# A change to a kernel

A Trainium2 kernel in raw Bass. Each change is traced through the code before it is run; then its result is given, and at the end why.

## The inputs

The reference program's inputs, by name, type and shape:

~~~text
dense_ctx: float32 [1024, 16]
ids: int32 [1024, 32]
tbl_0: float32 [1000, 16]
tbl_1: float32 [1000, 16]
tbl_2: float32 [1000, 16]
tbl_3: float32 [1250, 16]
tbl_4: float32 [12500, 16]
tbl_5: float32 [125000, 16]
tbl_6: float32 [125000, 16]
tbl_7: float32 [1250, 16]
tbl_8: float32 [1000, 16]
tbl_9: float32 [1250, 16]
tbl_10: float32 [1250, 16]
tbl_11: float32 [125000, 16]
tbl_12: float32 [1000, 16]
tbl_13: float32 [1000, 16]
tbl_14: float32 [12500, 16]
tbl_15: float32 [125000, 16]
tbl_16: float32 [12500, 16]
tbl_17: float32 [125000, 16]
tbl_18: float32 [125000, 16]
tbl_19: float32 [12500, 16]
tbl_20: float32 [1250, 16]
tbl_21: float32 [1000, 16]
tbl_22: float32 [125000, 16]
tbl_23: float32 [1000, 16]
tbl_24: float32 [1000, 16]
tbl_25: float32 [12500, 16]
tbl_26: float32 [1250, 16]
tbl_27: float32 [1000, 16]
tbl_28: float32 [12500, 16]
tbl_29: float32 [1000, 16]
tbl_30: float32 [1000, 16]
tbl_31: float32 [1000, 16]
W_top1: float32 [208, 512]
b_top1: float32 [512]
W_top2: float32 [512, 256]
b_top2: float32 [256]
W_top3: float32 [256, 1]
L0_rec_W0: float32 [32, 32, 64]
L0_rec_W1: float32 [32, 64, 64]
L0_rec_W2: float32 [32, 64, 64]
~~~

## The kernel

This version passes the check below. Lines that stand in the diff are not repeated here, as marked.

~~~python
import concourse.bass as bass
from concourse import mybir
# ... lines 3 to 36 stand in the diff
    if layer == 2:
# ... lines 38 to 72 stand in the diff
    with ExitStack() as ctx:
        def sb(name, shape, dt=fp32):
            return ctx.enter_context(nc.sbuf_tensor(name, shape, dt))
        def ps(name, shape):
            return ctx.enter_context(nc.psum_tensor(name, shape, fp32))
# ... lines 78 to 86 stand in the diff
        first = sb("first", [P, N])
        prod = sb("prod", [P, RING, N])
        prod_pool = sb("prod_pool", [P, POOL_SLOTS, N])
        square = sb("square", [M, N])
        x1_pool = sb("x1_pool", [P, N])
        x2_pool = sb("x2_pool", [P, N])
        relu_out = [sb(f"relu_out{i}", [P, BLK]) for i in range(3)]
        z = sb("z", [P, 3, COLS])
        w_1 = sb("w_1", [P, G, K])
        w_1b = sb("w_1b", [P, G, K])
        w_sq = sb("w_sq", [M, K])
        w_2 = sb("w_2", [P, T, K])
        w_3 = sb("w_3", [P, T, K])
# ... lines 100 to 106 stand in the diff
        at = [0, 0]
        def room(i, n):
            at[i] += n
            assert at[i] <= (2 * G * N, RING * N)[i]
# ... lines 111 to 126 stand in the diff
        turned = sem("turned")
        scratch_in = [sem(f"scratch_in{i}") for i in range(2)]
        first_in = sem("first_in")
        tile_in = [sem(f"tile_in{t}") for t in range(G)]
        spread_in = [sem(f"spread_in{i}") for i in range(BUFFERS)]
        x0_ready = sem("x0_ready")
        prod_ready, prod_free = sem("prod_ready"), sem("prod_free")
        pool_ready, pool_free = sem("pool_ready"), sem("pool_free")
        square_ready, square_free = sem("square_ready"), sem("square_free")
        x_ready = [sem(f"x{l + 1}_ready") for l in range(2)]
        x_pool_ready = [sem(f"x{l + 1}_pool_ready") for l in range(2)]
        relu_ready = [sem(f"relu_ready{l}") for l in range(3)]
# ... lines 139 to 162 stand in the diff
            return (x1, x0)[g][:, t * BLK:(t + 1) * BLK]
        def to_y(g):
            return x2[0:1, g * BLK:(g + 1) * BLK]
        block = ctx.enter_context(nc.Block())
# ... lines 167 to 206 stand in the diff
                load_group(u + 1, 0)
                if u >= 1:
                    sp.wait_ge(prod_ready, made(3, u - 1, 3))
                load_group(u + 1, 1)
                sp.wait_ge(prod_ready, made(3, u, 0))
# ... lines 212 to 274 stand in the diff
                if layer < 3:
# ... lines 276 to 284 stand in the diff
                for i in range(len(steps_of(1, u))):
# ... lines 286 to 370 stand in the diff
            act.dma_start(w_2[:, :, :], w2).then_inc(weights_in, 16)
            act.dma_start(w_3[:, :, :], w3).then_inc(weights_in, 16)
# ... lines 373 to 394 stand in the diff
                    act.wait_ge(h1_mm, 2 * t + g + 1)
                    nc.scalar.activation(h_1[:, t, g, :], to_h1(t, g), ACT.Relu, bias=b_1[:, t:t + 1]).then_inc(h1_out, 1)
            for g in range(2):
                for t in range(H2 // P):
                    act.wait_ge(h2_mm, 2 * g + t + 1)
                    nc.scalar.activation(h_2[:, t, g, :], to_h2(t, g), ACT.Relu, bias=b_2[:, t:t + 1]).then_inc(h2_out, 1)
            for g in range(2):
                act.wait_ge(y_mm, g + 1)
# ... lines 403 to 438 stand in the diff
                        pe.wait_ge(prod_ready, made(number, u, i))
                        t, count = steps_of(number, u)[i]
# ... lines 441 to 457 stand in the diff
            for t in range(H1 // P):
# ... lines 459 to 469 stand in the diff
                pe.wait_ge(h1_out, 2 * (H1 // P - 1) + g + 1)
                for t in range(H2 // P):
                    for s in range(H1 // P):
                        last = nc.tensor.matmul(to_h2(t, g), w_top2[:, s, t * P:(t + 1) * P], h_1[:, s, g, :],
                                                start=s == 0, stop=s == H1 // P - 1)
                    last.then_inc(h2_mm, 1)
            for g in range(2):
                for s in range(H2 // P):
                    pe.wait_ge(h2_out, 2 * g + s + 1)
                    last = nc.tensor.matmul(to_y(g), w_top3[:, s:s + 1], h_2[:, s, g, :],
                                            start=s == 0, stop=s == H2 // P - 1)
                last.then_inc(y_mm, 1)
def kernel(**inputs):
    import numpy as np
    import concourse.bacc as bacc
    from concourse.bass_utils import run_bass_kernel_spmd
    nc = bacc.Bacc("TRN2", target_bir_lowering=False, num_devices=1)
    arrays = {}
    def give(name, a):
        arrays[name] = np.ascontiguousarray(a)
        return nc.dram_tensor(name, arrays[name].shape, mybir.dt.from_np(arrays[name].dtype),
# ... lines 491 to 497 stand in the diff
    field = (i[:, None] + 8 * r[:, None] + np.arange(T)) % M
    other = ((i + 4 * r - 1) % M)[:, None] + np.zeros(G, np.int64)
    mine = field[:, 0:G]
# ... lines 501 to 508 stand in the diff
            give("wt2", inputs["W_top2"]), give("bt2", inputs["b_top2"]),
            give("wt3", inputs["W_top3"])]
    out = nc.dram_tensor("y_out_dram", (B, 1), mybir.dt.float32, kind="ExternalOutput").ap()
    build(nc, *args, out)
    r = run_bass_kernel_spmd(nc, [arrays], core_ids=[0])
    return r.results[0]["y_out_dram"]
~~~

## The check

Each version is built for the chip and then run in the instruction-level simulator with its race detector on. The run must end, and the outputs must be finite and agree with the reference within bounds. A version can fail by a data race, a semaphore race, a deadlock, NaN or inf, wrong values, a read of memory that it has not written, or a refusal by the build. The simulator fills memory that was never written with NaN and refuses most reads of bytes that still belong to an earlier tile.

## Change 1, to the kernel above

~~~diff
--- before.py
+++ after.py
@@ -3,34 +3,49 @@
 from contextlib import ExitStack
 B, M, D, K = 1024, 32, 16, 64
 P = 128
-UNITS = 16
-S = B // UNITS
+S = 64
 N = S * D
 BLK = N // 2
 T = M * K // P
 G = 4
 GROUPS = T // G
-F = 2
-J = M // F
+J = 16
 ROWS = 3 * M
 RING = 12
 BUFFERS = 6
 H1, H2 = 512, 256
-COLS = UNITS * (S // 2)
+HALVES = 2
+UNITS = HALVES + (B - HALVES * S // 2) // S
+LAST = UNITS - 1
+FULL = (UNITS - HALVES) * S // 2
+COLS = FULL + HALVES * S // 2
 STEP = 4
 RUN = P // STEP
 BASE_ROW = M - 1
 POOL_SLOTS = 4
 AHEAD = 5
 MIDDLE = 11
+def half(u):
+    return u < HALVES
+def width(u):
+    return N // 2 if half(u) else N
+def fields(u):
+    return J // 2 if half(u) else J
+def copies(u, f):
+    return 3 if f * fields(u) < J else 2
+def stores(u):
+    return sum(copies(u, f) for f in range(4)) if half(u) else 8
+def z_at(u):
+    return FULL + u * S // 2 if half(u) else (u - HALVES) * S // 2
 def pool_tiles(layer, u):
-    return () if (layer, u) == (2, 0) else (5, 6, 7)
+    return () if (layer, u) in ((2, 0), (3, 0), (2, 1)) else (5, 6, 7)
 def steps_of(layer, u):
     if layer == 1:
         return ((0, 1), (1, 1), (2, 1), (3, 1)) if u == 0 else ((0, 4),)
+    second = 1 if pool_tiles(layer, u) else 4
     if layer == 2:
-        return (0, 2), (2, 2), (4, 4 if u == 0 else 1), (8, 4), (12, 2), (14, 2)
-    return (0, 4), (4, 1), (8, 4), (12, 4)
+        return (0, 2), (2, 2), (4, second), (8, 4), (12, 2), (14, 2)
+    return (0, 4), (4, second), (8, 4), (12, 4)
 def order_of(layer, u):
     if not pool_tiles(layer, u):
         return [("step", i) for i in range(len(steps_of(layer, u)))]
@@ -38,35 +53,55 @@
         return [("step", 0), ("step", 1), ("pool", 0), ("step", 2), ("pool", 1), ("pool", 2),
                 ("step", 3), ("step", 4), ("step", 5)]
     return [("step", 0), ("step", 1), ("pool", 0), ("pool", 1), ("step", 2), ("pool", 2), ("step", 3)]
-def stages():
-    yield 1, 0
-    for u in range(UNITS):
-        yield 2, u
-        if u + 1 < UNITS:
-            yield 1, u + 1
-        yield 3, u
+CUT = 2
+CUT_ORDER = ([("step", 0), ("step", 1), ("pool", 0), ("pool", 1), ("pool", 2)], [("step", 2), ("step", 3)])
+def sequence():
+    def every(layer, u):
+        return [(layer, u, i) for i in range(len(steps_of(layer, u)))]
+    yield from every(1, 0)
+    for u in range(LAST):
+        yield from every(2, u)
+        yield from every(1, u + 1)
+        if u + 1 < LAST:
+            yield from every(3, u)
+    yield from every(3, LAST - 1)[:CUT]
+    yield from every(2, LAST)
+    yield from every(3, LAST - 1)[CUT:]
+    yield from every(3, LAST)
 def places():
-    out, owner, at, made, number, pool = {}, [0] * RING, 0, 0, 0, {}
-    for layer, u in stages():
-        for i, (_, count) in enumerate(steps_of(layer, u)):
-            if at + count > RING:
-                at = 0
-            out[layer, u, i] = number, at, max(owner[at:at + count]), made + count
-            for k in range(count):
-                made += 1
-                owner[at + k] = made
-            at += count
-            number += 1
-        if layer > 1:
-            for i in range(len(pool_tiles(layer, u))):
-                pool[layer, u, i] = len(pool)
-    return out, pool
-PLACES, POOL_PLACES = places()
+    out, owner, at, made = {}, [0] * RING, 0, 0
+    for number, (layer, u, i) in enumerate(sequence()):
+        count = steps_of(layer, u)[i][1]
+        if at + count > RING:
+            at = 0
+        out[layer, u, i] = number, at, max(owner[at:at + count]), made + count
+        for k in range(count):
+            made += 1
+            owner[at + k] = made
+        at += count
+    return out
+def pool_places():
+    order = [(layer, u) for u in range(LAST - 1) for layer in (2, 3)]
+    order += [(2, LAST - 1), (3, LAST - 1), (2, LAST), (3, LAST)]
+    tiles = [(layer, u, i) for layer, u in order for i in range(len(pool_tiles(layer, u)))]
+    return {tile: k for k, tile in enumerate(tiles)}
+def banks():
+    order = [(1, 0)]
+    for u in range(LAST):
+        order += [(2, u), (1, u + 1), (3, u)]
+    order += [(2, LAST), (3, LAST)]
+    out, had = {}, {}
+    for n, stage in enumerate(order):
+        bank = out[2, LAST][0] if stage == (3, LAST) else n % 2
+        out[stage] = bank, had.get(bank)
+        had[bank] = stage
+    return out
+PLACES, POOL_PLACES, BANKS = places(), pool_places(), banks()
 def made(layer, u, i=-1):
     return PLACES[layer, u, i % len(steps_of(layer, u))][0] + 1
 def used(layer, u):
     return PLACES[layer, u, len(steps_of(layer, u)) - 1][3]
-def build(nc, ids, base, table, dense_t, w1a, w1b, wsq, w2, w3, wt1, bt1, wt2, bt2, wt3, out):
+def build(nc, ids0, ids, table, dense_t, w1a, w1b, wsq, w2, w3, wt1, bt1, wt2, bt2, wt3, out):
     fp32, i32 = mybir.dt.float32, mybir.dt.int32
     ALU = mybir.AluOpType
     ACT = mybir.ActivationFunctionType
@@ -78,9 +113,9 @@
         def sem(name):
             return ctx.enter_context(nc.semaphore(name))
         scratch = nc.dram_tensor("x0_scratch", (UNITS, ROWS, N), fp32, kind="Internal").ap()
-        ids_sb = sb("ids_sb", [P, UNITS, J], i32)
-        base_sb = sb("base_sb", [P, 1, J], i32)
-        idx = sb("idx", [P, UNITS, J], i32)
+        ids0_sb = sb("ids0_sb", [P, 2, J // 2], i32)
+        ids_sb = sb("ids_sb", [P, J // 2 + (UNITS - HALVES + 1) * J], i32)
+        idx = sb("idx", [P, J + (UNITS - HALVES) * J], i32)
         rows = [sb(f"rows{i}", [P, J * D]) for i in range(2)]
         xt = [sb(f"xt{i}", [P, S * D // 4]) for i in range(2)]
         spread = sb("spread", [P, BUFFERS, G, N])
@@ -100,7 +135,8 @@
         b_1 = sb("b_1", [P, H1 // P])
         b_2 = sb("b_2", [P, H2 // P])
         w_top3 = sb("w_top3", [P, H2 // P])
-        free = (GROUPS * (UNITS - 1) + GROUPS) % BUFFERS
+        warm = sb("warm", [1, 1])
+        free = (GROUPS * LAST + GROUPS) % BUFFERS
         assert free + 2 <= BUFFERS
         old = [spread[:, free:free + 2, :, :].rearrange("p g t n -> p (g t n)"),
                prod[:, :, :].rearrange("p t n -> p (t n)")]
@@ -111,16 +147,16 @@
             return old[i][:, at[i] - n:at[i]]
         w_top1 = room(0, 3 * H1).rearrange("p (l n) -> p l n", n=H1)
         w_dense = room(0, H1)
-        dense = room(0, COLS)
+        dense = room(0, BLK)
         w_top2 = room(0, H1 // P * H2).rearrange("p (s n) -> p s n", n=H2)
-        h_1 = room(1, H1 // P * 2 * COLS).rearrange("p (s g n) -> p s g n", g=2, n=COLS)
-        h_2 = room(1, H2 // P * 2 * COLS).rearrange("p (s g n) -> p s g n", g=2, n=COLS)
-        y = room(1, 2 * COLS)[0:1, :].rearrange("p (g n) -> p g n", n=COLS)
+        h_1 = room(1, H1 // P * 2 * BLK).rearrange("p (s g n) -> p s g n", g=2, n=BLK)
+        h_2 = room(1, H2 // P * 2 * BLK).rearrange("p (s g n) -> p s g n", g=2, n=BLK)
+        y = room(1, 2 * BLK)[0:1, :].rearrange("p (g n) -> p g n", n=BLK)
         acc = [ps(f"acc{i}", [P, BLK]) for i in range(2)]
         x1 = ps("x1", [P, N])
         x2 = ps("x2", [P, N])
         x0 = ps("x0", [P, N])
-        ids_in, ids_rest_in, consts_in, tower_in = sem("ids_in"), sem("ids_rest_in"), sem("consts_in"), sem("tower_in")
+        ids0_in, ids_in, consts_in, tower_in = sem("ids0_in"), sem("ids_in"), sem("consts_in"), sem("tower_in")
         weights_in, small_in = sem("weights_in"), sem("small_in")
         idx_ready, w1_folded = sem("idx_ready"), sem("w1_folded")
         gathered = [sem(f"gathered{i}") for i in range(2)]
@@ -139,24 +175,39 @@
         summed = [sem(f"summed{l}") for l in range(3)]
         h1_mm, h1_out, h2_mm, h2_out = sem("h1_mm"), sem("h1_out"), sem("h2_mm"), sem("h2_out")
         y_mm, y_out, stored = sem("y_mm"), sem("y_out"), sem("stored")
+        def gathers_done(u):
+            return 16 * sum(fields(v) for v in range(u % 2, u + 1, 2))
+        def stores_done(u):
+            return 16 * sum(stores(v) for v in range(u % 2, u + 1, 2))
         def tiles(u, t, n):
             q = GROUPS * u + t // G
             assert t % G + n <= G
-            return spread[:, q % BUFFERS, t % G:t % G + n, :]
+            return spread[:, q % BUFFERS, t % G:t % G + n, 0:width(u)]
         def loaded(u, t):
             if u == 0 and t < G:
                 return tile_in[t], 16
             q = GROUPS * u + t // G
             return spread_in[q % BUFFERS], 16 * (q // BUFFERS + (q % BUFFERS > 0))
-        def store(engine, u, f):
-            times = 3 - f
-            for g in range(2):
-                for c in range(2):
-                    to = scratch[u, J * f, g * BLK + c * (BLK // 2)]
-                    to = bass.AP(tensor=to.tensor, offset=to.offset, ap=[[N, J], [M * N, times], [1, BLK // 2]])
-                    at0 = 64 * f + 32 * g + 16 * c
-                    src = xt[u % 2][at0:at0 + J, :].rearrange("p (a n) -> p a n", a=1)
-                    engine.dma_start(to, src.to_broadcast([J, times, BLK // 2])).then_inc(scratch_in[u % 2], 16)
+        def x2_of(u):
+            return x0 if u == LAST else x2
+        def x2_pool_of(u):
+            return x1_pool if u == LAST else x2_pool
+        def store_half(engine, u, f):
+            for copy in range(copies(u, f)):
+                to = scratch[u, J // 2 * f + M * copy, 0]
+                to = bass.AP(tensor=to.tensor, offset=to.offset, ap=[[N // 8, 4], [N, J // 2], [1, N // 8]])
+                engine.dma_start(to, xt[u % 2][32 * f:32 * f + 32, 0:N // 8]).then_inc(scratch_in[u % 2], 16)
+        def store(engine, u):
+            for f in range(2):
+                for g in range(2):
+                    for c in range(2):
+                        to = scratch[u, J * f, g * BLK + c * (BLK // 2)]
+                        to = bass.AP(tensor=to.tensor, offset=to.offset,
+                                     ap=[[N, J], [M * N, copies(u, f)], [1, BLK // 2]])
+                        at0 = 64 * f + 32 * g + 16 * c
+                        src = xt[u % 2][at0:at0 + J, :].rearrange("p (a n) -> p a n", a=1)
+                        engine.dma_start(to, src.to_broadcast([J, copies(u, f), BLK // 2])).then_inc(
+                            scratch_in[u % 2], 16)
         def to_h1(t, g):
             return (x1, x0, x2)[t][:, g * BLK:(g + 1) * BLK] if t < 3 else acc[g][:, :]
         def to_h2(t, g):
@@ -167,40 +218,47 @@
         @block.sync
         def _(sp):
             def load_first(u):
-                sp.wait_ge(scratch_in[u % 2], 128 * (u // 2 + 1))
+                sp.wait_ge(scratch_in[u % 2], stores_done(u))
                 if u:
                     sp.wait_ge(x0_ready, u)
+                n = width(u)
                 src = scratch[u, BASE_ROW, :]
-                src = bass.AP(tensor=src.tensor, offset=src.offset, ap=[[N, RUN], [4 * N, STEP], [1, N]])
-                sp.dma_start(first[:, :], src).then_inc(first_in, 16)
+                src = bass.AP(tensor=src.tensor, offset=src.offset, ap=[[N, RUN], [4 * N, STEP], [1, n]])
+                sp.dma_start(first[:, 0:n], src).then_inc(first_in, 16)
             def load(u, t, count, landed):
                 src = scratch[u, t, :]
-                src = bass.AP(tensor=src.tensor, offset=src.offset, ap=[[N, RUN], [8 * N, STEP], [N, count], [1, N]])
-                sp.dma_start(tiles(u, t, count), src).then_inc(landed, 16)
+                src = bass.AP(tensor=src.tensor, offset=src.offset,
+                              ap=[[N, RUN], [8 * N, STEP], [N, count], [1, width(u)]])
+                if count == 1:
+                    src = bass.AP(tensor=src.tensor, offset=src.offset,
+                                  ap=[[N, RUN], [8 * N, STEP], [1, width(u)]])
+                    sp.dma_start(tiles(u, t, 1)[:, 0, :], src).then_inc(landed, 16)
+                elif half(u):
+                    for k in range(count):
+                        load(u, t + k, 1, landed)
+                else:
+                    sp.dma_start(tiles(u, t, count), src).then_inc(landed, 16)
             def load_group(u, g):
-                sp.wait_ge(scratch_in[u % 2], 128 * (u // 2 + 1))
+                sp.wait_ge(scratch_in[u % 2], stores_done(u))
                 load(u, G * g, G, loaded(u, G * g)[0])
-            for f in range(F):
-                sp.dma_start(ids_sb[64 * f:64 * f + 64, 0:1, :],
-                             ids.rearrange("(u s) (f j) -> f s u j", s=S, f=F)[f, :, 0:1, :]).then_inc(ids_in, 16)
-            for f in range(F):
-                sp.dma_start(ids_sb[64 * f:64 * f + 64, 1:UNITS, :],
-                             ids.rearrange("(u s) (f j) -> f s u j", s=S, f=F)[f, :, 1:UNITS, :]).then_inc(ids_rest_in, 16)
+            sp.dma_start(ids0_sb[:, :, :], ids0).then_inc(ids0_in, 16)
+            sp.dma_start(ids_sb[:, :], ids).then_inc(ids_in, 16)
             sp.wait_ge(turned, 1)
-            store(sp, 0, 0)
+            for f in range(0, 4, 2):
+                store_half(sp, 0, f)
             load_first(0)
             for t in range(G):
                 load(0, t, 1, tile_in[t])
             sp.wait_ge(tile_in[1], 16)
-            load_group(0, 1)
-            sp.wait_ge(tile_in[3], 16)
-            load_group(0, 2)
-            sp.wait_ge(*loaded(0, G))
-            load_group(0, 3)
-            for u in range(UNITS - 1):
+            for g in range(1, GROUPS):
+                load_group(0, g)
+            for u in range(LAST):
                 sp.wait_ge(turned, u + 2)
-                for f in range(F):
-                    store(sp, u + 1, f)
+                if half(u + 1):
+                    for f in range(4):
+                        store_half(sp, u + 1, f)
+                else:
+                    store(sp, u + 1)
                 load_first(u + 1)
                 if u >= 1:
                     sp.wait_ge(prod_ready, made(3, u - 1, 2))
@@ -212,63 +270,71 @@
                 sp.wait_ge(square_ready, u + 1)
                 load_group(u + 1, 2)
                 sp.wait_ge(prod_ready, made(3, u, 1))
-                sp.wait_ge(pool_ready, POOL_PLACES[3, u, 2] + 1)
+                if pool_tiles(3, u):
+                    sp.wait_ge(pool_ready, POOL_PLACES[3, u, 2] + 1)
                 load_group(u + 1, 3)
-            sp.wait_ge(prod_ready, made(3, UNITS - 2))
+            sp.wait_ge(prod_ready, made(3, LAST - 1))
             for g in range(2):
                 own = slice(64 * g, 64 * g + K)
                 sp.dma_start(w_top1[own, :, :], wt1[0:3 * K, :].rearrange("(l k) n -> k l n", k=K)).then_inc(tower_in, 16)
                 own = slice(64 * g, 64 * g + D)
                 sp.dma_start(w_dense[own, :], wt1[3 * K:3 * K + D, :]).then_inc(tower_in, 16)
-                sp.dma_start(dense[own, :].rearrange("p (u b) -> p u b", u=UNITS),
-                             dense_t.rearrange("d (u g b) -> g d u b", g=2, u=UNITS)[g]).then_inc(tower_in, 16)
+                sp.dma_start(dense[own, :], dense_t[g]).then_inc(tower_in, 16)
             sp.dma_start(w_top2[:, :, :], wt2.rearrange("(s p) n -> p s n", p=P)).then_inc(tower_in, 16)
             sp.wait_ge(y_out, 2)
             for g in range(2):
-                sp.dma_start(out.rearrange("(u g b) o -> g o u b", g=2, u=UNITS)[g],
-                             y[:, g, :].rearrange("p (u b) -> p u b", u=UNITS)).then_inc(stored, 16)
-            sp.wait_ge(stored, 32)
+                sp.dma_start(out[HALVES * S // 2:B, :].rearrange("(u g b) o -> g o u b", g=2, b=S // 2)[g],
+                             y[:, g, 0:FULL].rearrange("p (u b) -> p u b", b=S // 2)).then_inc(stored, 16)
+                sp.dma_start(out[g * S // 2:(g + 1) * S // 2, :].rearrange("b o -> o b"),
+                             y[:, g, FULL:BLK]).then_inc(stored, 16)
+            sp.wait_ge(stored, 64)
         @block.gpsimd
         def _(pool):
             def gather(u, part):
                 if part.start == 0 and u >= 2:
                     pool.wait_ge(turned, u - 1)
-                for j in range(J)[part]:
+                at0 = u * J // 2 if half(u) else HALVES * J // 2 + (u - HALVES) * J
+                for j in range(fields(u))[part]:
                     nc.gpsimd.indirect_dma_start(
                         rows[u % 2][:, j * D:(j + 1) * D], None, table,
-                        bass.IndirectOffsetOnAxis(ap=idx[:, u, j:j + 1], axis=0)).then_inc(gathered[u % 2], 16)
+                        bass.IndirectOffsetOnAxis(ap=idx[:, at0 + j:at0 + j + 1], axis=0)).then_inc(gathered[u % 2], 16)
             def products(u, layer):
-                x = (x1_pool, x2_pool)[layer - 2]
-                pool.wait_ge(x_pool_ready[layer - 2], u + 1)
+                x = x1_pool if layer == 2 else x2_pool_of(u)
+                if pool_tiles(layer, u):
+                    pool.wait_ge(x_pool_ready[layer - 2], u + 1)
                 for i, t in enumerate(pool_tiles(layer, u)):
                     k = POOL_PLACES[layer, u, i]
                     pool.wait_ge(*loaded(u, t))
                     if k >= POOL_SLOTS:
                         pool.wait_ge(pool_free, k - POOL_SLOTS + 1)
-                    nc.gpsimd.tensor_tensor(prod_pool[:, k % POOL_SLOTS, :], tiles(u, t, 1)[:, 0, :], x[:, :],
-                                            ALU.mult).then_inc(pool_ready, 1)
+                    nc.gpsimd.tensor_tensor(prod_pool[:, k % POOL_SLOTS, 0:width(u)], tiles(u, t, 1)[:, 0, :],
+                                            x[:, 0:width(u)], ALU.mult).then_inc(pool_ready, 1)
             pool.wait_ge(idx_ready, 1)
             gather(0, slice(0, J))
             pool.wait_ge(idx_ready, 2)
             gather(1, slice(0, J))
             gather(2, slice(0, AHEAD))
-            for u in range(UNITS):
+            for u in range(LAST - 1):
                 products(u, 2)
                 if u + 2 < UNITS:
-                    gather(u + 2, slice(AHEAD, MIDDLE))
-                if u + 2 < UNITS:
-                    gather(u + 2, slice(MIDDLE, J))
+                    gather(u + 2, slice(AHEAD, J))
                 products(u, 3)
                 if u + 3 < UNITS:
                     gather(u + 3, slice(0, AHEAD))
+            products(LAST - 1, 2)
+            products(LAST - 1, 3)
+            products(LAST, 2)
+            products(LAST, 3)
         @block.vector
         def _(dve):
             def turn(u):
-                dve.wait_ge(gathered[u % 2], 16 * J * (u // 2 + 1))
+                dve.wait_ge(gathered[u % 2], gathers_done(u))
                 if u >= 2:
-                    dve.wait_ge(scratch_in[u % 2], 128 * (u // 2))
-                nc.vector.transpose(xt[u % 2][:, :].rearrange("p (b e) -> p e b", e=D // 2),
-                                    rows[u % 2][:, :].rearrange("p (j e c) -> p e c j", e=D // 2, c=2)).then_inc(turned, 1)
+                    dve.wait_ge(scratch_in[u % 2], stores_done(u - 2))
+                n = fields(u) * D
+                e = D // 4 if half(u) else D // 2
+                nc.vector.transpose(xt[u % 2][:, 0:n].rearrange("p (b e) -> p e b", e=e),
+                                    rows[u % 2][:, 0:n].rearrange("p (j e c) -> p e c j", e=e, c=D // e)).then_inc(turned, 1)
             def multiply(layer, u, i, x):
                 t, count = steps_of(layer, u)[i]
                 _, at, free, _ = PLACES[layer, u, i]
@@ -276,9 +342,10 @@
                     dve.wait_ge(*loaded(u, t))
                 if free:
                     dve.wait_ge(prod_free, free)
+                n = width(u)
                 nc.vector.tensor_tensor(
-                    prod[:, at:at + count, :], tiles(u, t, count),
-                    x[:, :].rearrange("p (a n) -> p a n", a=1).to_broadcast([P, count, N]),
+                    prod[:, at:at + count, 0:n], tiles(u, t, count),
+                    x[:, 0:n].rearrange("p (a n) -> p a n", a=1).to_broadcast([P, count, n]),
                     ALU.mult).then_inc(prod_ready, 1)
             def layer_1(u):
                 dve.wait_ge(x0_ready, u + 1)
@@ -286,85 +353,104 @@
                     multiply(1, u, i, x0)
             def sum_d(u, layer):
                 dve.wait_ge(relu_ready[layer], u + 1)
-                nc.vector.tensor_reduce(z[:, layer, u * 32:(u + 1) * 32],
-                                        relu_out[layer][:, :].rearrange("p (e b d) -> p b e d", e=2, d=D // 2),
+                n = width(u) // 2
+                nc.vector.tensor_reduce(z[:, layer, z_at(u):z_at(u) + S // 2],
+                                        relu_out[layer][:, 0:n].rearrange("p (c b e) -> p b c e", c=2, b=S // 2),
                                         axis=mybir.AxisListType.XY, op=ALU.add).then_inc(summed[layer], 1)
-            dve.wait_ge(ids_in, 48)
-            nc.vector.tensor_tensor(idx[:, 0, :], ids_sb[:, 0, :], base_sb[:, 0, :], ALU.add).then_inc(idx_ready, 1)
-            dve.wait_ge(ids_rest_in, 32)
-            nc.vector.tensor_tensor(idx[:, 1:UNITS, :], ids_sb[:, 1:UNITS, :],
-                                    base_sb[:, :, :].to_broadcast([P, UNITS - 1, J]), ALU.add).then_inc(idx_ready, 1)
+            base = J // 2 + (UNITS - HALVES) * J
+            dve.wait_ge(ids0_in, 16)
+            nc.vector.tensor_tensor(idx[:, 0:J // 2], ids0_sb[:, 0, :], ids0_sb[:, 1, :], ALU.add).then_inc(idx_ready, 1)
+            dve.wait_ge(ids_in, 16)
+            nc.vector.tensor_tensor(idx[:, J // 2:J], ids_sb[:, 0:J // 2], ids0_sb[:, 1, :], ALU.add)
+            nc.vector.tensor_tensor(idx[:, J:].rearrange("p (u j) -> p u j", j=J),
+                                    ids_sb[:, J // 2:base].rearrange("p (u j) -> p u j", j=J),
+                                    ids_sb[:, base:base + J].rearrange("p (a j) -> p a j", a=1).to_broadcast(
+                                        [P, UNITS - HALVES, J]), ALU.add).then_inc(idx_ready, 1)
             dve.wait_ge(consts_in, 48)
             nc.vector.tensor_tensor(w_1[:, :, :], w_1[:, :, :], w_1b[:, :, :], ALU.add).then_inc(w1_folded, 1)
             turn(0)
             layer_1(0)
-            for u in range(UNITS):
+            turn(1)
+            for u in range(LAST):
                 dve.wait_ge(x_ready[0], u + 1)
                 for i in range(len(steps_of(2, u))):
                     multiply(2, u, i, x1)
-                    if u == 0 and i == 2:
-                        turn(1)
                 if u == 0:
                     sum_d(0, 0)
-                if u + 1 < UNITS:
-                    layer_1(u + 1)
+                layer_1(u + 1)
                 dve.wait_ge(x_ready[1], u + 1)
-                for i in range(len(steps_of(3, u))):
-                    if i == 3 and u + 2 < UNITS:
-                        turn(u + 2)
-                    multiply(3, u, i, x2)
-                    if i == 2:
-                        sum_d(u, 1)
-                if u + 1 < UNITS:
+                if u + 1 < LAST:
+                    for i in range(len(steps_of(3, u))):
+                        if i == (1 if u == 0 else 3) and u + 2 < UNITS:
+                            turn(u + 2)
+                        multiply(3, u, i, x2)
+                        if i == 2:
+                            sum_d(u, 1)
                     sum_d(u + 1, 0)
-            sum_d(UNITS - 1, 2)
+            for i in range(CUT):
+                multiply(3, LAST - 1, i, x2)
+            sum_d(LAST - 1, 1)
+            dve.wait_ge(x_ready[0], LAST + 1)
+            for i in range(len(steps_of(2, LAST))):
+                multiply(2, LAST, i, x1)
+            sum_d(LAST, 0)
+            for i in range(CUT, len(steps_of(3, LAST - 1))):
+                multiply(3, LAST - 1, i, x2)
+            dve.wait_ge(x_ready[1], LAST + 1)
+            for i in range(len(steps_of(3, LAST))):
+                multiply(3, LAST, i, x2_of(LAST))
+                if i == 1:
+                    sum_d(LAST, 1)
+            sum_d(LAST, 2)
         @block.scalar
         def _(act):
-            def spread_out(to, src):
+            def spread_out(u, to, src):
+                n = width(u) // 2
                 for blk in range(2):
-                    for half in range(2):
-                        last = nc.scalar.activation(to[K * half:K * half + K, blk * BLK:(blk + 1) * BLK],
-                                                    src[K * blk:K * blk + K, :], ACT.Relu)
+                    for side in range(2):
+                        last = nc.scalar.activation(to[K * side:K * side + K, blk * n:(blk + 1) * n],
+                                                    src[K * blk:K * blk + K, 0:n], ACT.Relu)
                 return last
             def sum_3(u):
                 act.wait_ge(relu_ready[2], u + 1)
-                kept = relu_out[2][:, :].rearrange("p (e b d) -> p b e d", e=2, d=D // 2)
+                kept = relu_out[2][:, 0:width(u) // 2].rearrange("p (c b e) -> p b c e", c=2, b=S // 2)
                 for b in range(S // 2):
                     last = nc.scalar.activation(kept[:, b, :, :], kept[:, b, :, :], ACT.Copy,
-                                                accum_out=z[:, 2, u * 32 + b:u * 32 + b + 1])
+                                                accum_out=z[:, 2, z_at(u) + b:z_at(u) + b + 1])
                 last.then_inc(summed[2], 1)
             def keep(u, layer, src):
                 if u:
                     act.wait_ge(summed[layer], u)
-                nc.scalar.activation(relu_out[layer][:, :], src[:, :], ACT.Relu).then_inc(relu_ready[layer], 1)
+                n = width(u) // 2
+                nc.scalar.activation(relu_out[layer][:, 0:n], src[:, 0:n], ACT.Relu).then_inc(relu_ready[layer], 1)
             def base_tile(u):
                 act.wait_ge(first_in, 16 * (u + 1))
                 if u:
                     act.wait_ge(prod_ready, made(1, u - 1))
-                nc.scalar.activation(x0[:, :], first[:, :], ACT.Copy).then_inc(x0_ready, 1)
+                nc.scalar.activation(x0[:, 0:width(u)], first[:, 0:width(u)], ACT.Copy).then_inc(x0_ready, 1)
             def squares(u):
                 act.wait_ge(*loaded(u, 0))
                 if u:
                     act.wait_ge(square_free, u)
-                nc.scalar.activation(square[:, :], tiles(u, 0, 1)[0:M, 0, :], ACT.Square).then_inc(square_ready, 1)
+                nc.scalar.activation(square[:, 0:width(u)], tiles(u, 0, 1)[0:M, 0, :],
+                                     ACT.Square).then_inc(square_ready, 1)
             def after_1(u):
-                src = acc[0] if u == 0 else acc[(3 * u - 1) % 2]
+                src = acc[BANKS[1, u][0]]
                 act.wait_ge(square_free, u + 1)
-                spread_out(x1, src).then_inc(x_ready[0], 1)
-                spread_out(x1_pool, src).then_inc(x_pool_ready[0], 1)
+                spread_out(u, x1, src).then_inc(x_ready[0], 1)
+                spread_out(u, x1_pool, src).then_inc(x_pool_ready[0], 1)
                 keep(u, 0, src)
             def after_2(u):
-                src = acc[(3 * u + 1) % 2]
+                src = acc[BANKS[2, u][0]]
                 act.wait_ge(prod_free, used(2, u))
-                spread_out(x2, src).then_inc(x_ready[1], 1)
+                spread_out(u, x2_of(u), src).then_inc(x_ready[1], 1)
                 if u == 0:
                     squares(1)
-                spread_out(x2_pool, src).then_inc(x_pool_ready[1], 1)
+                spread_out(u, x2_pool_of(u), src).then_inc(x_pool_ready[1], 1)
                 keep(u, 1, src)
             def after_3(u):
                 act.wait_ge(prod_free, used(3, u))
-                keep(u, 2, acc[(3 * u + 3) % 2])
-            act.dma_start(base_sb[:, :, :], base).then_inc(ids_in, 16)
+                keep(u, 2, acc[BANKS[3, u][0]])
             act.dma_start(w_1[:, :, :], w1a).then_inc(consts_in, 16)
             act.dma_start(w_1b[:, :, :], w1b).then_inc(consts_in, 16)
             act.dma_start(w_sq[:, :], wsq).then_inc(consts_in, 16)
@@ -373,22 +459,27 @@
             act.dma_start(b_1[:, :], bt1.rearrange("(t p) -> p t", p=P), allow_slow_non_contiguous=True).then_inc(small_in, 16)
             act.dma_start(b_2[:, :], bt2.rearrange("(t p) -> p t", p=P), allow_slow_non_contiguous=True).then_inc(small_in, 16)
             act.dma_start(w_top3[:, :], wt3.rearrange("(t p) o -> p (t o)", p=P), allow_slow_non_contiguous=True).then_inc(small_in, 16)
+            act.wait_ge(consts_in, 48)
+            nc.scalar.activation(warm[:, :], w_sq[0:1, 0:1], ACT.Relu)
             act.wait_ge(turned, 1)
-            store(act, 0, 1)
+            for f in range(1, 4, 2):
+                store_half(act, 0, f)
             base_tile(0)
             squares(0)
             after_1(0)
-            for u in range(UNITS):
-                if u + 1 < UNITS:
-                    base_tile(u + 1)
-                    if u:
-                        squares(u + 1)
+            for u in range(LAST):
+                base_tile(u + 1)
+                if u:
+                    squares(u + 1)
                 after_2(u)
-                if u + 1 < UNITS:
-                    after_1(u + 1)
-                after_3(u)
-                if u + 1 < UNITS:
+                after_1(u + 1)
+                if u + 1 < LAST:
+                    after_3(u)
                     sum_3(u)
+            after_2(LAST)
+            after_3(LAST - 1)
+            sum_3(LAST - 1)
+            after_3(LAST)
             act.wait_ge(small_in, 48)
             for t in range(H1 // P):
                 for g in range(2):
@@ -403,36 +494,34 @@
                 nc.scalar.activation(y[:, g, :], to_y(g), ACT.Copy).then_inc(y_out, 1)
         @block.tensor
         def _(pe):
-            def contract(to, w, moving, start, stop):
+            def contract(u, to, w, moving, start, stop):
+                n = width(u) // 2
                 for blk in range(2):
-                    last = nc.tensor.matmul(to[K * blk:K * blk + K, :], w, moving[:, blk * BLK:(blk + 1) * BLK],
+                    last = nc.tensor.matmul(to[K * blk:K * blk + K, 0:n], w, moving[:, blk * n:(blk + 1) * n],
                                             start=start, stop=stop)
                 return last
+            def bank_of(layer, u):
+                bank, before = BANKS[layer, u]
+                if before:
+                    pe.wait_ge(relu_ready[before[0] - 1], before[1] + 1)
+                return acc[bank]
             def layer_1(u):
-                to = acc[0] if u == 0 else acc[(3 * u - 1) % 2]
-                if u >= 2:
-                    pe.wait_ge(relu_ready[2], u - 1)
+                to = bank_of(1, u)
                 for i, (t, count) in enumerate(steps_of(1, u)):
                     pe.wait_ge(prod_ready, made(1, u, i))
                     at = PLACES[1, u, i][1]
                     for k in range(count):
-                        contract(to, w_1[:, t + k, :], prod[:, at + k, :], t + k == 0, False).then_inc(prod_free, 1)
+                        contract(u, to, w_1[:, t + k, :], prod[:, at + k, :], t + k == 0, False).then_inc(prod_free, 1)
                 pe.wait_ge(square_ready, u + 1)
-                last = contract(to, w_sq[:, :], square[:, :], False, True)
-                last.then_inc(square_free, 1)
-            def layer(u, number):
+                contract(u, to, w_sq[:, :], square[:, :], False, True).then_inc(square_free, 1)
+            def layer(u, number, order, done=0):
                 w = (w_2, w_3)[number - 2]
-                to = acc[(3 * u + (1 if number == 2 else 3)) % 2]
-                if number == 2:
-                    pe.wait_ge(relu_ready[0], u + 1)
-                else:
-                    pe.wait_ge(relu_ready[1], u + 1)
-                done = 0
-                for kind, i in order_of(number, u):
+                to = acc[BANKS[number, u][0]] if done else bank_of(number, u)
+                for kind, i in order:
                     if kind == "pool":
                         k = POOL_PLACES[number, u, i]
                         pe.wait_ge(pool_ready, k + 1)
-                        contract(to, w[:, pool_tiles(number, u)[i], :], prod_pool[:, k % POOL_SLOTS, :], False,
+                        contract(u, to, w[:, pool_tiles(number, u)[i], :], prod_pool[:, k % POOL_SLOTS, :], False,
                                  False).then_inc(pool_free, 1)
                         done += 1
                     else:
@@ -441,17 +530,22 @@
                         at = PLACES[number, u, i][1]
                         for k in range(count):
                             done += 1
-                            contract(to, w[:, t + k, :], prod[:, at + k, :], done == 1,
+                            contract(u, to, w[:, t + k, :], prod[:, at + k, :], done == 1,
                                      done == T).then_inc(prod_free, 1)
+                return done
             pe.wait_ge(consts_in, 48)
             pe.wait_ge(w1_folded, 1)
             layer_1(0)
             pe.wait_ge(weights_in, 32)
-            for u in range(UNITS):
-                layer(u, 2)
-                if u + 1 < UNITS:
-                    layer_1(u + 1)
-                layer(u, 3)
+            for u in range(LAST):
+                layer(u, 2, order_of(2, u))
+                layer_1(u + 1)
+                if u + 1 < LAST:
+                    layer(u, 3, order_of(3, u))
+            done = layer(LAST - 1, 3, CUT_ORDER[0])
+            layer(LAST, 2, order_of(2, LAST))
+            layer(LAST - 1, 3, CUT_ORDER[1], done)
+            layer(LAST, 3, order_of(3, LAST))
             pe.wait_ge(tower_in, 112)
             for l in range(3):
                 pe.wait_ge(summed[l], UNITS)
@@ -459,11 +553,18 @@
                 for l in range(3):
                     for g in range(2):
                         own = slice(64 * g, 64 * g + K)
-                        nc.tensor.matmul(to_h1(t, g), w_top1[own, l, t * P:(t + 1) * P], z[own, l, :],
-                                         start=l == 0, stop=False)
+                        nc.tensor.matmul(to_h1(t, g)[:, 0:FULL], w_top1[own, l, t * P:(t + 1) * P],
+                                         z[own, l, 0:FULL], start=l == 0, stop=False)
                 for g in range(2):
                     own = slice(64 * g, 64 * g + D)
-                    nc.tensor.matmul(to_h1(t, g), w_dense[own, t * P:(t + 1) * P], dense[own, :],
+                    nc.tensor.matmul(to_h1(t, g)[:, 0:FULL], w_dense[own, t * P:(t + 1) * P], dense[own, 0:FULL],
+                                     start=False, stop=True)
+                for g in range(HALVES):
+                    for l in range(3):
+                        nc.tensor.matmul(to_h1(t, g)[:, FULL:BLK], w_top1[:, l, t * P:(t + 1) * P],
+                                         z[:, l, z_at(g):z_at(g) + S // 2], start=l == 0, stop=False)
+                    own = slice(64 * g, 64 * g + D)
+                    nc.tensor.matmul(to_h1(t, g)[:, FULL:BLK], w_dense[own, t * P:(t + 1) * P], dense[own, FULL:BLK],
                                      start=False, stop=True).then_inc(h1_mm, 1)
             pe.wait_ge(small_in, 48)
             for g in range(2):
@@ -491,7 +592,14 @@
                               kind="ExternalInput").ap()
     tables = [np.asarray(inputs[f"tbl_{i}"]) for i in range(M)]
     starts = np.cumsum([0] + [len(t) for t in tables[:-1]]).astype(np.int32)
-    base = np.repeat(starts.reshape(F, 1, J), S, axis=1).reshape(P, 1, J)
+    ids = np.asarray(inputs["ids"])
+    halves = ids[0:HALVES * S // 2].reshape(HALVES, S // 2, 4, J // 2).transpose(0, 2, 1, 3).reshape(HALVES, P, J // 2)
+    rest = ids[HALVES * S // 2:].reshape(-1, S, 2, J).transpose(2, 1, 0, 3).reshape(P, -1)
+    offsets4 = np.repeat(starts.reshape(4, 1, J // 2), S // 2, axis=1).reshape(P, J // 2)
+    offsets2 = np.repeat(starts.reshape(2, 1, J), S, axis=1).reshape(P, J)
+    dense = np.asarray(inputs["dense_ctx"]).T
+    full = dense[:, HALVES * S // 2:].reshape(D, -1, 2, S // 2).transpose(2, 0, 1, 3).reshape(2, D, FULL)
+    dense_t = np.concatenate([full, dense[:, 0:HALVES * S // 2].reshape(D, HALVES, S // 2).transpose(1, 0, 2)], axis=2)
     w0, w1, w2 = (np.asarray(inputs[f"L0_rec_W{i}"]) for i in range(3))
     p = np.arange(P)
     i, r = p // STEP, p % STEP
@@ -501,8 +609,9 @@
     twice = (mine - other) % M == M // 2
     w1b = w0[other, mine]
     w1b[twice] = 0.0
-    args = [give("ids", inputs["ids"]), give("base", base), give("table", np.concatenate(tables)),
-            give("dense_t", np.asarray(inputs["dense_ctx"]).T),
+    args = [give("ids0", np.stack([halves[0], offsets4], axis=1)),
+            give("ids_rest", np.concatenate([halves[1], rest, offsets2], axis=1)),
+            give("table", np.concatenate(tables)), give("dense_t", dense_t),
             give("w1a", w0[mine, other]), give("w1b", w1b), give("wsq", w0[field[0:M, 0], field[0:M, 0]]),
             give("w2", w1[field, (p % K)[:, None]]), give("w3", w2[field, (p % K)[:, None]]),
             give("wt1", inputs["W_top1"]), give("bt1", inputs["b_top1"]),
~~~

### Trace

1. Hunks in order.
- Constants: UNITS = 2 + 960/64 = 17, LAST = 16, FULL = 480, COLS = 544. Units 0 and 1 are half units of width 512 with 8 fields per partition.
- `pool_tiles`/`steps_of`: no pool tiles for (2,0), (3,0), (2,1).
- `sequence`, `places`, `pool_places`, `banks`: new order with stage (3,15) cut, and an acc bank map.
- Buffers: `ids0_sb`, `ids_sb`, `idx`, `warm`, `z`, and the tower rooms.
- Helpers: `gathers_done`, `stores_done`, `tiles`, `store_half`, `store`. `loaded` appears as unchanged context.
- SP: `load` splits half units into single-tile DMAs, and the store, tower and output DMAs change.
- Pool: gather offsets and product widths. DVE: turn, widths, cut tail. ACT: widths, banks, tail. PE: `bank_of`, cut, tower columns.
- Host: packed ids and dense_t.

2. Space, in bytes per partition. first 4096, prod 49152, prod_pool 16384, square and the two x pools 12288, relu_out 6144, z 6528, w_1/w_1b/w_sq 2304, w_2/w_3 8192, spread 98304, rows and xt 4096, ids and idx 64+1056+1024 = 2144, small vectors and `warm` 36. The sum is 209668, against about 208 KiB. It fits with about 3,100 left. The tower rooms are 3584 of 8192 and 7168 of 12288 fp32 elements.

3. Host packing. halves[1] has 8 columns, rest 15*16 = 240, offsets2 16: 264 in all, equal to 8 + 16*16. `base` = 248, so the offsets sit at 248:264. idx columns 0:8, 8:16 and 16:256 are all written before `idx_ready` reaches 2; the middle add has no increment of its own, but the next DVE instruction carries it, and the Trainium skill (TensorE: Matmul & The Clock Gate) calls the VectorE queue strict FIFO. The layout is consistent.

4. Half-unit layout. The transpose with e=4, c=4, j=8 gives xt[32f+8c+j, 4b+e]. `store_half` writes `[[N // 8, 4], [N, J // 2], [1, N // 8]]`, which sends partition 8c+j to row j, column 128c. Copies are 3,3,2,2, covering rows 0 to 79. The loads reach at most 31+31+12 = 74 and 15+31+24 = 70. Each element is named once.

5. Do the store counts match? `stores(0)` = 10, split into SP 3+2 and ACT 3+2, so scratch_in[0] gets 160 = `stores_done(0)`. Unit 1 gives 160 on scratch_in[1], unit 2 adds 128. Gathers: 128 for unit 0, 384 through unit 2. `gather(2, slice(0, AHEAD))` waits turned >= 1, so no increment for unit 2 mixes into unit 0's wait. The counts agree.

6. Banks and tail. Stage (2,u) has n = 3u+1, (1,u+1) n = 3u+2, (3,u) n = 3u+3. At the end: (1,16) bank 1, (3,15) n=48 bank 0, (2,16) n=49 bank 1, (3,16) bank 1 after relu_ready[1] >= 17. The open (3,15) group keeps bank 0, and CUT_ORDER[0] leaves done = 4+1+3 = 8, then 16 = T. The other group lives in another bank, so its start does not clear these bits. DVE order (3,15)[0:2], (2,16), (3,15)[2:], (3,16) equals `sequence`, and PE follows it.

7. Does the tail block? sum_d(15,1) needs after_2(15), already issued. after_1(16) needs square_free 17, which needs relu_ready[2] >= 15, given by after_3(14). keep(16,1) needs summed[1] >= 16, from sum_d(15,1). keep(16,2) needs summed[2] >= 16, from sum_3(15). No cycle. Reuse of x0 and x1_pool at LAST waits `prod_free >= used(2, 16)`, by which PE has consumed the readers' results.

8. Now spread_in. The writer is `load_group`: `load(u, G * g, G, loaded(u, G * g)[0])`. For u = 0, g = 1 that is load(0, 4, 4, spread_in[1]). count is 4, so the first branch is skipped. `elif half(u)` holds: `for k in range(count): load(u, t + k, 1, landed)`. Each call ends in `.then_inc(landed, 16)`. Four DMAs therefore add 64 to spread_in[1] where a full unit's single DMA adds 16.

9. Does the wait value account for that? `loaded` is `16 * (q // BUFFERS + (q % BUFFERS > 0))`. For u=0, t=4: q=1, value 16*(0+1) = 16. The total after those loads is 64. Groups q=1 to 7 all belong to half units: q=2,3,4,5 wait 16, q=6 waits 16 on spread_in[0], q=7 waits 32 on spread_in[1], where q=1 alone already brings 64. Only q=0 escapes, since it uses one `tile_in` per tile.

10. First consumer by hand. DVE in unit 0, layer 2, step 2 is (4, 4), because (2,0) has no pool tiles. `dve.wait_ge(*loaded(u, t))` is wait spread_in[1] >= 16, then `tensor_tensor` reads `tiles(0, 4, 4)`, four tiles from four DMAs. Nothing between the four loads waits for one to land; they are issued back to back from SP. The Trainium skill (DMA: Bandwidth & Descriptors) states that DMAs sharing a semaphore in flight can jointly fill a count, and that DMAs of one issuing engine do not complete in FIFO order. So 16 can be met by any of the four, or by parts of several.

11. Could another wait order the missing tiles? Before this step DVE has waited tile_in[0..3], x0_ready and x_ready[0]. PE and ACT by then have waited on tile_in and squares(0) only, whose `loaded(0, 0)` is tile_in[0]. `load_group` waits on scratch_in, not on spread_in, and the hunk removes `sp.wait_ge(*loaded(0, G))`. Nothing covers tiles 5, 6, 7. The same read is thus also an unordered data access.

12. Later full units inherit the shift. Unit 2 group 0 is q=8, spread_in[2]: q=2 left 64 there, the wait is 16*(1+1) = 32, already passed before q=8 lands. Unit 2 could read the previous contents of buffer 2, a data race even without partial completion.

13. Tower. Columns 0:480 finish their group before 480:512 of that bank starts. to_h1 bank g is released by h1_mm 2t+g+1. Output DMAs number 4, matching stored 64. Sound.

14. Weighing. The half-unit split raises each group's increments to 64 while `loaded` still asks for 16 or 32. This is in the code on every schedule. The first affected wait, spread_in[1] >= 16 on DVE in unit 0, can be met by different increments of four unordered DMAs; it comes before the tensor read that it fails to order. The forecast is a semaphore race first, with the data race on spread close behind as the alternative report, and wrong values a distant third.

Verdict before the run: it fails with a semaphore race (chance of passing: 4 in 100).

### Result

The version failed with a semaphore race.

~~~text
SemaphoreRace: DVE (I-1644) waits for semaphore $119 spread_in1 >= 16, which can be met by SP (I-68) (incremented it to 16) and also by SP (I-71) (incremented it to 64): on hardware the wait may pass after either.
~~~

## Trying a fix

Steps 8 to 10 found this fault: `load` sends four DMAs for group 1 of unit 0, SP (I-68) to (I-71) raising spread_in1 to 16 and on to 64, while DVE (I-1644) waits for 16. Step 12's stale counts for later units need the same repair.

~~~diff
--- before.py
+++ after.py
@@ -188,5 +188,6 @@
                 return tile_in[t], 16
             q = GROUPS * u + t // G
-            return spread_in[q % BUFFERS], 16 * (q // BUFFERS + (q % BUFFERS > 0))
+            return spread_in[q % BUFFERS], 16 * sum(G if half(p // GROUPS) else 1
+                                                    for p in range(q % BUFFERS, q + 1, BUFFERS) if p)
         def x2_of(u):
             return x0 if u == LAST else x2
~~~

The sum counts 64 for each half-unit group and 16 for each full one, leaving out q=0. Thus q=1 waits 64, q=7 waits 128 and q=8 waits 80, each the whole total. SP reloads a buffer only after its consumers, so later increments follow earlier waits. No space or instruction is added. The larger waits ask only for loads already issued; the remaining risk is a fault in the reordered tail or tower that this race hid. Chance of passing: 86 in 100.

The patched version passed the check.

The run confirms that the patched version ends with no race reported and right values; it was not run on a chip. The patch cures the fault: each wait asks for every increment issued up to its group, 64 per half-unit group and 16 per full one. It gives up no part of the change, and the four single-tile DMAs stay. The words "already issued" in the try are too strong: a wait may start before SP has issued its group's loads, and it then holds until they have landed. All reads of these counts go through `loaded`, so the printed code shows no second place to mend.

## Why change 1 failed

By the message, the wait for 16 can be met by different increments. Increments that such a wait does not count are harmless when they are ordered after the wait, or after the increments that it counted; the other loads of the group are ordered after neither. The original kernel kept the `loaded` formula true by issuing one DMA per group after the first group, which had one `tile_in` per tile.

A chip would be harmed too (not run): the Trainium skill (DMA: Bandwidth & Descriptors) says that DMAs in flight on a shared semaphore can jointly fill a count, and that completion is not FIFO per issuing engine. The four tiles could be read after one DMA's worth of increments.

The trace in hindsight. The forecast was right, by the right cause; steps 8 to 10 decided it.

Step 11 is false in "PE and ACT by then have waited on tile_in": PE has no `tile_in` wait and waits on `prod_ready` and `square_ready`, among others. Of the two only ACT waits on `tile_in[0]`, and it also waits on others such as `first_in`.

The sum 209668, the banks and the store counts recount correctly. Step 12's stale count (64 already there, 32 awaited) follows from the code and was not reported; in the patched version that wait is 80. Step 3 leans on a FIFO queue for completion of the middle add. The patched version passed with that add unchanged, and that settles nothing for the chip.

To carry over. When a change splits one DMA into several on the same semaphore, recompute every wait value derived from the old increment count, including later trips round the buffer ring. A wait for 16 then no longer means that the group has landed.
